# A change to a kernel

A Trainium2 kernel in raw Bass. Each change is traced through the code before it is run; then its result is given, and at the end why.

## The inputs

The reference program's inputs, by name, type and shape:

~~~text
L0_attn_x: float32 [2, 1024, 128]
L0_attn_Wq: float32 [128, 128]
L0_attn_Wk: float32 [128, 128]
L0_attn_Wv: float32 [128, 128]
L0_attn_Wo: float32 [128, 128]
L0_attn_Wd: float32 [1, 128]
L0_attn_bd: float32 [1]
L0_attn_out_scale: float32 [1]
L0_ffn_routers: float32 [4, 128, 16]
L0_ffn_W1: float32 [16, 128, 512]
L0_ffn_W2: float32 [16, 512, 128]
L1_attn_W_ctrl: float32 [128, 864]
L1_attn_b_ctrl: float32 [864]
L1_attn_W_block: float32 [64, 2, 2]
L1_attn_qconv_w: float32 [128, 4]
L1_attn_kconv_w: float32 [128, 4]
L1_attn_vconv_w: float32 [128, 4]
L1_attn_rms_m_w: float32 [8]
L1_attn_rms_v_w: float32 [128]
L1_attn_W_out: float32 [256, 128]
L1_attn_b_out: float32 [128]
L1_ffn_router_w: float32 [8, 128]
L1_ffn_router_b: float32 [8]
L1_ffn_expert_w: float32 [8, 128, 128]
L1_ffn_expert_b: float32 [8, 128]
~~~

## The kernel

This version passes the check below. Parts that the changes do not touch are left out, as marked.

~~~python
import math
import concourse.bass as bass
from concourse import mybir
from contextlib import ExitStack
F32 = mybir.dt.float32
BF16 = mybir.dt.bfloat16
I32 = mybir.dt.int32
ALU = mybir.AluOpType
ACT = mybir.ActivationFunctionType
AX_X = mybir.AxisListType.X
def build(nc, ins, out):
    x_in = ins["L0_attn_x"]
    B, S, D = x_in.shape
    P = 128
    N = B * S
    NT = N // P
    TB = S // P
# ... lines 18 to 23 left out
    G = 4
    NG = NT // G
# ... lines 26 to 28 left out
    E1 = ins["L1_ffn_expert_w"].shape[0]
    HD = ins["L1_attn_rms_m_w"].shape[0]
    H = D // HD
    K = ins["L1_attn_qconv_w"].shape[1]
    NCTRL = ins["L1_attn_W_ctrl"].shape[1]
    sizes = [D, D // 2, D, D, D, D, H, H, D]
    OFF = [sum(sizes[:n]) for n in range(len(sizes) + 1)]
    HS = 2
    HP = H // HS
    DP = D // HS
    CH = P // HS
    C = N // CH
    NC = S // C
    CB = 512 // C
    SB = 512 // DP
    XN = 2 * HD * HP * HD
    QR = 4
    JP = P // DP
    CG = 4
    NCG = NC // CG
    VL = 16
# ... lines 50 to 72 stand in the diff
    with ExitStack() as ctx:
        def sb(name, shape, dt=F32):
            return ctx.enter_context(nc.sbuf_tensor(name, shape, dt))
        def sem(name):
            return ctx.enter_context(nc.semaphore(name))
        PS = ctx.enter_context(nc.psum_tensor("PS", [P, 8, 512], F32))
        W1s = sb("W1s", [P, E * FF])
        W2s = sb("W2s", [P, E * FC * D])
        xres = sb("xres", [P, NT, D])
        xrow = sb("xrow", [P, NT, XW])
        xcur = xrow[:, :, 0:D]
# ... lines 84 to 92 left out
        ident = sb("ident", [P, P])
# ... lines 94 to 97 left out
        after = sb("after", [P, P])
# ... lines 99 to 117 left out
        mx = sb("mx", [P, NT])
# ... lines 119 to 143 left out
        ebias = ew_raw[:, 0:G, :]
# ... lines 145 to 153 left out
        obias = sb("obias", [P, D])
# ... lines 155 to 158 left out
        wmcol = sb("wmcol", [P, 1])
        wvcol = sb("wvcol", [P, 2])
        wo_m = sb("wo_m", [P, D])
        wo_v = sb("wo_v", [P, 2, D])
        headsel = sb("headsel", [P, H])
        headmean = sb("headmean", [P, H])
        headof = sb("headof", [P, H])
        headin = sb("headin", [P, HP])
        perm = sb("perm", [P, P])
        seqmean = sb("seqmean", [P, B])
        eps_col = sb("eps_col", [P, 1])
        eps_kq = sb("eps_kq", [P, 1])
        ones_row = sb("ones_row", [1, P])
        abraw = sb("abraw", [P, C, 2 * HP])
        ab = sb("ab", [P, C, 2 * HP])
        nstd = wraw[:, :, :].rearrange("p n d -> p (n d)").rearrange("p (n m) -> p n m", n=2)
        pred = ex[:, :, :].rearrange("p t e -> p (t e)")[:, 0:2 * HD * HP].rearrange("p (c h) -> p c h", h=HP)
        scratch = plane_tmp[:, :]
        vprod = wT[:, :, :].rearrange("p n d -> p (n d)")[:, 0:8 * VC].rearrange("p (r i q c) -> p r i q c", r=2, i=2, q=2)
        yprod = scratch[:, 0:4 * VC].rearrange("p (r i c) -> p r i c", r=2, i=2)
# ... lines 179 to 185 stand in the diff
        rev1 = rev[:, E - E1:E]
        U = 2 * S
        u = [W1s[:, n * U:(n + 1) * U] for n in range(4)] + [W2s[:, n * U:(n + 1) * U] for n in range(4)]
# ... lines 189 to 197 left out
        Mt = mpl.rearrange("p r i (t c) -> p r i t c", t=VL)
        Zt = zneg.rearrange("p r (t c) -> p r t c", t=VL)
        Kc = qT[:, :].rearrange("p (t h i) -> p t h i", t=C, h=HP)
        Qc = kT[:, :].rearrange("p (t h i) -> p t h i", t=C, h=HP)
        Vc = vtok[:, :, :].rearrange("p t d -> p (t d)").rearrange("p (t h i) -> p t h i", t=C, h=HP)
# ... lines 203 to 209 left out
        qeffT = u[4].rearrange("p (t c) -> p t c", t=C)
        olocT = swt[:, :, :].rearrange("p b (t c) -> p (b t) c", c=CH)
        PT = qT[:, 0:HD * CH].rearrange("p (i c) -> p i c", i=HD)
# ... lines 213 to 219 stand in the diff
        vT = u[7].rearrange("p (r t) -> p r t", r=2)
        vsq = slotbuf[:, 0:U].rearrange("p (r t) -> p r t", r=2)
        vstd, vinv = mx[:, :].rearrange("p (b t) -> p b t", b=B), first
        scaled = u[6].rearrange("p (n e o) -> p n e o", n=2, e=E1)
        oT = u[2]
        osq = wdec[:, :, :].rearrange("p b t -> p (b t)")
        ostd = ex[:, :, :].rearrange("p t e -> p (t e)")
        oinv = rt[:, :, :].rearrange("p t e -> p (t e)")
        oinvx = u[0]
        mT = u[1]
        selT = abraw[:, :, :].rearrange("p t h -> p (t h)")
# ... lines 231 to 285 left out
        ld_ebias = sem("ld_ebias")
# ... lines 287 to 293 left out
        pd_ev = sem("pd_ev")
# ... lines 295 to 309 left out
        sel_ready = sem("sel_ready")
        selT_mm = sem("selT_mm")
        selT_ev = sem("selT_ev")
# ... lines 313 to 316 left out
        rT_ev = sem("rT_ev")
        trans_mm = sem("trans_mm")
        trans_ev = sem("trans_ev")
        bd_ready = sem("bd_ready")
        s0_ready = sem("s0_ready")
        z_ready = sem("z_ready")
        scan_mm = [sem(f"scan_mm{b}") for b in range(B)]
        s_ready = [sem(f"s_ready{b}") for b in range(B)]
        bds_ready = sem("bds_ready")
        corr_mm = sem("corr_mm")
        y1_mm = sem("y1_mm")
        y1_ev = sem("y1_ev")
        ysum_mm = sem("ysum_mm")
        ysum_ev = sem("ysum_ev")
# ... lines 331 to 337 stand in the diff
        vstd_ready = sem("vstd_ready")
        vinv_ready = sem("vinv_ready")
        vp_mm = sem("vp_mm")
# ... lines 341 to 348 stand in the diff
        oms_mm = sem("oms_mm")
        ostd_ready = sem("ostd_ready")
        oinv_ready = sem("oinv_ready")
        oinvx_ready = sem("oinvx_ready")
        oinv_tr = sem("oinv_tr")
        m_ready = sem("m_ready")
        out_mm = sem("out_mm")
        x3_ready = sem("x3_ready")
        block = ctx.enter_context(nc.Block())
        LD_L1 = 16 * (4 + 2 * 3 + 6 * B + HS * HD + 2 * HS + 3)
# ... lines 359 to 370 left out
        def _(sp):
            for g in range(NG):
                sp.dma_start(xres[:, g * G:(g + 1) * G, :], x_tiles[:, g * G:(g + 1) * G, :]).then_inc(ld_x[g], 16)
# ... lines 374 to 446 left out
        def _(pool):
            seq = [0]
            def step(ins_):
                seq[0] += 1
                ins_.then_inc(pool_seq, 1)
                pool.wait_ge(pool_seq, seq[0])
# ... lines 453 to 532 left out
            def vec_join(m, z, m0, z0, m_out, z_out, n, op):
                for r in range(2):
                    seq[0] += 1
                    pool.tensor_tensor(vprod[:, r, :, :, 0:n], m[:, r, :, :].unsqueeze(2).to_broadcast([P, 2, 2, n]),
                                       m0, ALU.mult).then_inc(pool_seq, 1)
                step(pool.tensor_tensor(yprod[:, :, :, 0:n], m, z0.unsqueeze(1).to_broadcast([P, 2, 2, n]), ALU.mult))
                seq[0] += 1
                pool.tensor_tensor(m_out, vprod[:, :, 0, :, 0:n], vprod[:, :, 1, :, 0:n], ALU.add).then_inc(pool_seq, 1)
                step(pool.tensor_tensor(ysum[:, :, 0:n], yprod[:, :, 0, 0:n], yprod[:, :, 1, 0:n], ALU.add))
                return pool.tensor_tensor(z_out, ysum[:, :, 0:n], z, op)
# ... lines 543 to 545 left out
            def squared_lengths(n):
# ... lines 547 to 550 left out
                pool.tensor_tensor(nstd[:, n, :], sq[:, :, 0], sq[:, :, 1], ALU.add).then_inc(len2_ready, 1)
            pool.wait_ge(sincos, 2)
            step(pool.tensor_tensor(cosp, cosp, cosp, ALU.mult))
            pool.tensor_scalar(cosp, cosp, -2.0, 1.0, ALU.mult, ALU.add).then_inc(cos_ready, 1)
# ... lines 555 to 568 left out
            for t in range(C):
# ... lines 570 to 574 left out
                if t < 4:
# ... lines 576 to 581 left out
                    if t == 3:
                        step(pool.tensor_scalar(Zt[:, :, 0, :], Zt[:, :, 0, :], -1.0, None, ALU.mult))
                elif t < 4 + VSTEPS:
                    for v in range(1 + (t - 4) * (VL - 1) // VSTEPS, 1 + (t - 3) * (VL - 1) // VSTEPS):
# ... lines 586 to 596 stand in the diff
                for b in range(B):
                    pool.wait_ge(s_ready[b], CG * (g + 1) - 1)
                    c0 = b * NC + g * CG
                    pool.tensor_tensor(BDS[:, g % 2, b, :, :].rearrange("p c (j h) -> p (c j) h", h=HP),
# ... lines 601 to 606 stand in the diff
            def step(ins_):
                seq[0] += 1
                ins_.then_inc(dve_seq, 1)
                dve.wait_ge(dve_seq, seq[0])
            def norm_mean(n, g):
                tt = slice(g * G, (g + 1) * G)
                if n == 0:
                    dve.wait_ge(ld_x[g], 16)
                else:
                    dve.wait_ge(ld_tok[g], 16 * L)
                    dve.wait_ge(attn_added, B * (TB // G))
# ... lines 618 to 622 left out
            def norm_var(n, g):
                tt = slice(g * G, (g + 1) * G)
# ... lines 625 to 627 left out
                dve.tensor_scalar(stat[:, 1, tt], stat[:, 1, tt], 1.0 / D, 1e-5, ALU.mult, ALU.add).then_inc(ln_var, 1)
            def norm_scale(n, g):
                tt = slice(g * G, (g + 1) * G)
# ... lines 631 to 646 left out
            def route(l):
# ... lines 648 to 650 left out
                if l == 0:
                    dve.tensor_scalar(ldec[:, 0, :], lg[:, :, E], bd[:, 0:1], None, ALU.add).then_inc(dec_eps, 1)
# ... lines 653 to 817 left out
            def expert_sum(g):
                tt = slice(g * G, (g + 1) * G)
                dve.wait_ge(ysum_mm, (g + 1) * G)
                dve.tensor_tensor(xres[:, tt, :], xres[:, tt, :], PS[:, 6 + g % 2, :].rearrange("p (t d) -> p t d", t=G),
                                  ALU.add).then_inc(ysum_ev, 1)
            def route2():
                dve.tensor_tensor(lg1[:, 0, :, :], bank()[:, 0:NT * E1].rearrange("p (t e) -> p t e", t=NT),
                              rb1[:, :].unsqueeze(1).to_broadcast([P, NT, E1]), ALU.add).then_inc(pd_ev, 1)
                dve.wait_ge(pd_ev, job[0])
# ... lines 827 to 830 left out
            def choose2():
# ... lines 832 to 840 left out
                dve.tensor_tensor(sel[:, :, 0:E1], lg1[:, 0, :, :], wprob[:, :].unsqueeze(2).to_broadcast([P, NT, E1]),
                                  ALU.mult).then_inc(sel_ready, 1)
                dve.wait_ge(sel_ready, 1)
            for t in range(C):
# ... lines 845 to 857 left out
                elif t == ROUTE_AT + 2:
                    choose2()
                elif t in SUM_AT:
                    expert_sum(SUM_AT.index(t))
# ... lines 862 to 864 left out
                dve.tensor_tensor(xn, aX, tmp, ALU.subtract).then_inc(x_new, 1)
                dve.wait_ge(x_new, t + 1)
            def vec_start(k):
# ... lines 868 to 886 stand in the diff
                if n % 2 == 0:
                    step(dve.tensor_tensor(t4, Mt[:, r, i, :, :], y0[:, i, :].unsqueeze(1).to_broadcast([P, VL, VC]), ALU.mult))
                elif i == 0:
                    step(dve.tensor_tensor(Zt[:, r, :, :], Zt[:, r, :, :], t4, ALU.add))
                else:
                    dve.tensor_tensor(vT[:, r, :].rearrange("p (c t) -> p t c", t=VL), Zt[:, r, :, :], t4,
                                      ALU.add).then_inc(v_ready, 1)
                    dve.wait_ge(v_ready, r + 1)
            for k in range(VEARLY):
                vec_start(k)
            dve.wait_ge(trans_ev, 5)
            for b in range(B):
                dve.tensor_tensor(BD[:, 0, b, :, :].rearrange("p c (i h) -> p c i h", h=HP),
# ... lines 900 to 943 stand in the diff
                src = PS[:, half, :].rearrange("p (c t) -> p c t", t=C)
                cc = slice(half * (CH // NG), (half + 1) * (CH // NG))
                dve.tensor_tensor(oT[:, half * 512:(half + 1) * 512].rearrange("p (c t) -> p c t", t=C), src,
                                  olocT[:, :, cc].rearrange("p t c -> p c t"), ALU.add).then_inc(o_ready, 1)
            def lengths(n):
                half = ORDER[n]
                dve.wait_ge(ostd_ready, n + 1)
                dve.reciprocal(oinv[:, half * G * H:(half + 1) * G * H],
                               ostd[:, half * G * H:(half + 1) * G * H]).then_inc(oinv_ready, 1)
            def normed(n):
                half = ORDER[n]
# ... lines 955 to 985 stand in the diff
        @block.scalar
        def _(act):
            def norm_squares(n, g):
                act.wait_ge(centred, n * NG + g + 1)
                act.activation(xT[:, g * 512:(g + 1) * 512].rearrange("p (t d) -> p t d", t=G),
                               xcur[:, g * G:(g + 1) * G, :], ACT.Square).then_inc(squared, 1)
            def norm_roots(n, g):
                tt = slice(g * G, (g + 1) * G)
                act.wait_ge(ln_var, n * NG + g + 1)
                act.activation(stat[:, 2, tt], stat[:, 1, tt], ACT.Sqrt).then_inc(ln_std, 1)
            def tokens_T(l, g):
                act.wait_ge(xt_tr, l * NG + g + 1)
                act.activation(xT[:, g * 512:(g + 1) * 512], PS[:, g % 2, :], ACT.Copy).then_inc(xt_ready, 1)
# ... lines 999 to 1003 left out
            def qkv():
                for n in range(3 * NG):
# ... lines 1006 to 1012 left out
                    act.activation(dst, bank, ACT.Copy).then_inc(qkv_ready, 1)
            def attention(b):
                for j in reversed(range(TB)):
# ... lines 1016 to 1019 left out
                    act.activation(wdec[:, n % 2, 0:w], dist[:, S - w:S], ACT.Exp,
                                   scale=ldec[:, 2, b * TB + j:b * TB + j + 1]).then_inc(decay_w, 1)
                act.wait_ge(ret_mm, (b + 1) * TB)
                for h in range(S // 512):
                    if b:
                        act.wait_ge(proj_mm, b * (TB // G))
                    act.activation(retT[:, h * 512:(h + 1) * 512], PS[:, 4 + h, :], ACT.Copy).then_inc(ret_ev, 1)
            def tile_act(l, i, c):
# ... lines 1028 to 1034 left out
                if c >= 2:
# ... lines 1036 to 1040 left out
                    act.activation(yring[:, r, :], PS[:, 4 + c % 2, 0:D], ACT.Copy,
                                   scale=slot_w[:, r:r + 1]).then_inc(y_ev, 1)
# ... lines 1043 to 1088 left out
            def lengths(n):
                act.wait_ge(len2_ready, n + 1)
                act.activation(nstd[:, n, :], nstd[:, n, :], ACT.Sqrt, bias=eps_kq[:, 0:1]).then_inc(len_ready, 1)
# ... lines 1092 to 1123 left out
            for g in range(NG):
                act.activation(Vc[:, g * SB:(g + 1) * SB, :, :].rearrange("p t h i -> p (t h i)"), bank(), ACT.Copy).then_inc(pa_ev, 1)
            plane(2, zneg[:, 0, :], ACT.Silu)
            plane(3, zneg[:, 1, :], ACT.Silu)
            def reads_evac(g):
# ... lines 1129 to 1131 left out
                tt = slice(g * G, (g + 1) * G)
# ... lines 1133 to 1136 left out
                o.then_inc(rT_ev, 1)
            act.wait_ge(ab_ready, 1)
            act.wait_ge(xstate0, 1)
            def expert_scale(n):
                t = n // 2
                if t >= 2:
                    act.wait_ge(ysum_mm, t - 1)
                act.wait_ge(y1_mm, t + 1)
                act.wait_ge(sel_ready, 1)
                for e in range(n % 2 * (E1 // 2), (n % 2 + 1) * (E1 // 2)):
                    o = act.activation(scaled[:, t % 2, e, :], PS[:, 4 + e // 4, e % 4 * D:(e % 4 + 1) * D], ACT.Copy,
                                       scale=sel[:, t, e:e + 1])
                if n % 2:
                    o.then_inc(y1_ev, 1)
            for t in range(C):
# ... lines 1152 to 1159 left out
                if 2 <= t < 2 + NG:
                    g = t - 2
                    act.wait_ge(gate_mm, g + 1)
                    act.activation(gate[:, g * G:(g + 1) * G, :].rearrange("p t d -> p (t d)"), PS[:, 7, :],
                                   ACT.Sigmoid).then_inc(gate_ev, 1)
                if t == ROUTE_AT + 1:
                    act.wait_ge(sh1, 1)
                    act.activation(lg1[:, 2, :, :], lg1[:, 1, :, :], ACT.Exp).then_inc(ex1, 1)
                for n in HALVES_AT[t]:
# ... lines 1169 to 1175 stand in the diff
            for n in range(2):
                act.wait_ge(trans_mm, 2 + n)
                bank = PS[:, 1 + n, :].rearrange("p (i q c) -> p q i c", q=HS, c=CH)
                for q in range(HS):
                    act.activation(PT[part_rows(q), 4 * n:4 * n + 4, :], bank[part_rows(0), q, :, :], ACT.Copy).then_inc(trans_ev, 1)
            act.wait_ge(trans_mm, 4)
            act.activation(QT.rearrange("p (m j) c -> p j m c", j=JP), PS[:, 0, :].rearrange("p (j m c) -> p j m c", j=JP, c=CH),
# ... lines 1183 to 1189 stand in the diff
                act.wait_ge(vinv_ready, 1)
                g = ORDER[half]
                for t in range(g * G, (g + 1) * G):
# ... lines 1193 to 1217 stand in the diff
                act.activation(osq[:, half * 512:(half + 1) * 512], oT[:, half * 512:(half + 1) * 512],
                               ACT.Square).then_inc(osq_ready, 1)
# ... lines 1220 to 1226 stand in the diff
                act.wait_ge(oinv_ready, n + 1)
# ... lines 1228 to 1245 stand in the diff
                if l % L == 0:
                    pe.wait_ge(layer_x, l // L * NG + g + 1)
                else:
# ... lines 1249 to 1251 left out
                for t in range(G):
                    m = pe.transpose(PS[:, g % 2, t * P:(t + 1) * P], xcur[:, g * G + t, :], ident[:, :])
# ... lines 1254 to 1445 left out
            for t in range(NT):
                m = pe.matmul(o[:, t * E1:(t + 1) * E1], xT[:, t * P:(t + 1) * P], rw1[:, :], start=True, stop=True)
            m.then_inc(pd_mm, 1)
            pe.wait_ge(pa_ev, C_EV)
            def experts(t):
                if t:
                    pe.wait_ge(y1_ev, t)
                for n in range(E1 * D // 512):
                    m = pe.matmul(PS[:, 4 + n, :], xT[:, t * P:(t + 1) * P], ewT[:, n * 512:(n + 1) * 512],
                                  start=True, stop=True)
                m.then_inc(y1_mm, 1)
            def expert_sum(t):
# ... lines 1458 to 1471 stand in the diff
                pe.wait_ge(ysum_ev, NG - 1)
                for m in range(HD // JP):
                    o = pe.transpose(PS[:, 6, m * P:(m + 1) * P],
                                     x[:, HD + m * JP:HD + (m + 1) * JP, :, :].rearrange("p j h i -> p (j h i)"), ident[:, :])
                o.then_inc(trans_mm, 1)
                pe.wait_ge(rT_ev, C // G - 1)
                for n in range(2):
                    for i in range(4):
# ... lines 1480 to 1486 stand in the diff
                        cols = slice(j * 512 // JP, (j + 1) * 512 // JP)
                        o = pe.matmul(PS[part_rows(q), 0, cols], perm[:, j * DP:(j + 1) * DP],
                                      QT0[:, q, :, :].rearrange("p m c -> p (m c)"), start=True, stop=True)
                o.then_inc(trans_mm, 1)
            def reads(t):
                g = t // G
                if t % G == 0 and g >= 4:
                    pe.wait_ge(rT_ev, g - 3)
                pe.wait_ge(r_ready, t + 1)
                for i in range(HD):
                    m = pe.matmul(PS[:, g % 4, (t % G) * P:(t % G + 1) * P],
                                  qX[t % QR].rearrange("p c h i -> p (c h) i")[:, :, i], ident[:, :],
                                  start=(i == 0), stop=(i == HD - 1))
                m.then_inc(rT_mm, 1)
            experts(0)
            for t in range(C):
                if t < NG:
                    if t:
                        pe.wait_ge(gate_ev, t)
                    for n in range(G):
                        tt = t * G + n
                        pe.matmul(PS[:, 7, n * D:(n + 1) * D], xT[:, tt * P:(tt + 1) * P], wc[:, OFF[8]:OFF[9]],
                                  start=True, stop=False)
# ... lines 1510 to 1538 stand in the diff
                    else:
                        pe.wait_ge(bds_last, b + 1)
                ch = b * NC + c
                for q in range(HS):
# ... lines 1543 to 1568 stand in the diff
                    pe.wait_ge(bd_first, B)
                elif c % CG == 0:
                    pe.wait_ge(bd_ready, c // CG)
                for b in range(B):
                    pe.wait_ge(s_ready[b], c)
                    for q in range(HS):
# ... lines 1575 to 1632 stand in the diff
_INS = ["L0_attn_x", "L0_attn_Wq", "L0_attn_Wk", "L0_attn_Wv", "L0_attn_Wo", "L0_attn_Wd", "L0_attn_bd",
        "L0_attn_out_scale", "L0_ffn_routers", "L0_ffn_W1", "L0_ffn_W2", "L1_attn_W_ctrl", "L1_attn_b_ctrl",
        "L1_attn_W_block", "L1_attn_qconv_w", "L1_attn_kconv_w", "L1_attn_vconv_w", "L1_attn_rms_m_w",
# ... lines 1636 to 1657 left out
~~~

## The check

Each version is built for the chip and then run in the instruction-level simulator with its race detector on. The run must end, and the outputs must be finite and agree with the reference within bounds. A version can fail by a data race, a semaphore race, a deadlock, NaN or inf, wrong values, a read of memory that it has not written, or a refusal by the build. The simulator fills memory that was never written with NaN and refuses most reads of bytes that still belong to an earlier tile.

## Change 1, to the kernel above

~~~diff
--- before.py
+++ after.py
@@ -50,23 +50,28 @@
     VC = S // VL
     VP = VC // 2
     ORDER = (0, 2, 1, 3)
-    BIAS_AT = range(1, 1 + NG)
-    VEARLY, VSTART, VPER = 12, 1, 2
+    LAG = 5
+    VQ = VP // 2
+    VEARLY, VPER = 4, 2
+    VFILL = 1 + -(-(VQ - 1 - VEARLY) // VPER)
+    VFINAL = VFILL + 2
+    VADD = VFINAL + 9
+    VSUM, VINV = VADD + 1, VADD + 4
+    VPROJ = VINV + 1
+    READS_AT = NC // 2 + LAG + 1
+    LEN_AT, TURN_AT, PROJ_AT = READS_AT + 2, READS_AT + 5, READS_AT + 7
     ROUTE_AT = 1
     HALVES_AT = [(), (), (), ()] + [(2 * t - 8, 2 * t - 7) for t in range(4, 8)] + [(t,) for t in range(8, C)]
     EXPERTS_AT = {5: 1, 6: 2, 7: 3, 8: 4, **{2 * t - 1: t for t in range(5, NT)}}
     SUMS_AT = {5: 0, 6: 1, 7: 2, **{2 * t + 2: t for t in range(3, NT - 1)}}
-    SELT_AT = 9
+    SELT_AT = 4
     BK_AT = 3
     VSTEPS = C - 8
-    VODD = VSTART + -(-(VP - 1 - VEARLY) // VPER)
-    VFINAL = VODD + 1
-    VSUM, VINV = VFINAL + 10, VFINAL + 12
-    VPROJ = VINV + 1
     U_EV = 4 * NG + 3 * 2
     V_EV = U_EV + 2 * NG
     C_EV = V_EV + 2 * 2
-    assert B * NC * HS == P and B * (D // 2) == P and OFF[-1] == NCTRL and VPROJ + NG < NC
+    assert B * NC * HS == P and B * (D // 2) == P and OFF[-1] == NCTRL
+    assert VPROJ + 2 * NG < NC and PROJ_AT + 1 < NC
     assert D == P and (NS - PRE) % R == 0 and PRE > R
     xs_dram = [nc.dram_tensor(f"sorted_x{l}", [NS * P, XW], F32, kind="Internal") for l in range(L)]
     y_dram = nc.dram_tensor("results", [N + NS * P, D], F32, kind="Internal")
@@ -179,7 +184,9 @@
         ysum = scratch[:, 4 * VC:6 * VC].rearrange("p (r c) -> p r c", r=2)
         mpair = scratch[:, 6 * VC:6 * VC + 4 * VP].rearrange("p (r i c) -> p r i c", r=2, i=2)
         zpair = scratch[:, 8 * VC:8 * VC + 2 * VP].rearrange("p (r c) -> p r c", r=2)
-        yodd = scratch[:, 9 * VC:9 * VC + 2 * VP].rearrange("p (r c) -> p r c", r=2)
+        yfill = scratch[:, 9 * VC:9 * VC + 2 * VP].rearrange("p (r c) -> p r c", r=2)
+        mquad = scratch[:, 10 * VC:10 * VC + 4 * VQ].rearrange("p (r i c) -> p r i c", r=2, i=2)
+        zquad = scratch[:, 11 * VC:11 * VC + 2 * VQ].rearrange("p (r c) -> p r c", r=2)
         y0 = sb("y0", [P, 2, VC])
         lg1 = tcmpbuf[:, :].rearrange("p (n t e) -> p n t e", n=4, e=E1)
         sel = selbuf[:, :].rearrange("p (t e) -> p t e", t=NT)
@@ -213,7 +220,7 @@
         QT = qT[:, HD * CH:2 * HD * CH].rearrange("p (j c) -> p j c", j=HD)
         QT0 = u[2][:, 0:HD * CH].rearrange("p (q m c) -> p q m c", q=HS, c=CH)
         Sall = kT[:, 0:HD * CH].rearrange("p (c j) -> p c j", j=HD)
-        BD = u[0][:, 0:2 * B * CG * DP].rearrange("p (n b c m) -> p n b c m", n=2, b=B, c=CG)
+        BD = u[3][:, U // 2:U // 2 + 2 * B * CG * DP].rearrange("p (n b c m) -> p n b c m", n=2, b=B, c=CG)
         BDS = u[3][:, 0:2 * B * CG * DP].rearrange("p (n b c m) -> p n b c m", n=2, b=B, c=CG)
         gate = u[5].rearrange("p (t d) -> p t d", d=D)
         vproj = u[6].rearrange("p (t d) -> p t d", d=D)
@@ -331,7 +338,6 @@
         o_ready = sem("o_ready")
         planes_ready = sem("planes_ready")
         vec_done = sem("vec_done")
-        y0_ready = sem("y0_ready")
         v_ready = sem("v_ready")
         vsq_ready = sem("vsq_ready")
         vms_mm = sem("vms_mm")
@@ -341,8 +347,8 @@
         vp_ev = sem("vp_ev")
         gate_mm = sem("gate_mm")
         gate_ev = sem("gate_ev")
-        eb_mm = sem("eb_mm")
-        eb_ev = sem("eb_ev")
+        vadd_ready = sem("vadd_ready")
+        xg_ready = sem("xg_ready")
         bd_first = sem("bd_first")
         bds_last = sem("bds_last")
         osq_ready = sem("osq_ready")
@@ -586,11 +592,21 @@
                         vec_step(v)
                 elif t == 4 + VSTEPS:
                     m, z = Mt[:, :, :, VL - 1, :], Zt[:, :, VL - 1, :]
-                    vec_join(m[:, :, :, 1::2], z[:, :, 1::2], m[:, :, :, 0::2], z[:, :, 0::2], mpair, zpair, VP,
+                    step(vec_join(m[:, :, :, 1::2], z[:, :, 1::2], m[:, :, :, 0::2], z[:, :, 0::2], mpair, zpair, VP, ALU.add))
+                elif t == 5 + VSTEPS:
+                    vec_join(mpair[:, :, :, 1::2], zpair[:, :, 1::2], mpair[:, :, :, 0::2], zpair[:, :, 0::2], mquad, zquad, VQ,
                              ALU.add).then_inc(vec_done, 1)
             pool.wait_ge(r_ready, C)
             step(pool.memset(Sall[:, 0:1, :], 0.0))
             pool.memset(Sall[:, NC:NC + 1, :], 0.0).then_inc(s0_ready, 1)
+            def result_base(n):
+                tt = slice(ORDER[n] * G, (ORDER[n] + 1) * G)
+                pool.wait_ge(vp_ev, n + 1)
+                pool.wait_ge(ysum_ev, NG)
+                pool.wait_ge(gate_ev, NG)
+                step(pool.tensor_tensor(vproj[:, tt, :], vproj[:, tt, :], obias[:, :].unsqueeze(1).to_broadcast([P, G, D]), ALU.add))
+                step(pool.tensor_tensor(vproj[:, tt, :], vproj[:, tt, :], gate[:, tt, :], ALU.mult))
+                pool.tensor_tensor(xres[:, tt, :], xres[:, tt, :], vproj[:, tt, :], ALU.add).then_inc(xg_ready, 1)
             for g in range(NCG - 1):
                 if g >= 2:
                     pool.wait_ge(corr_mm, B * CG * (g - 1))
@@ -601,6 +617,8 @@
                                        Sall[:, c0:c0 + CG, :].rearrange("p c j -> p (c j)").unsqueeze(2).to_broadcast([P, CG * HD, HP]),
                                        headin[:, :].unsqueeze(1).to_broadcast([P, CG * HD, HP]),
                                        ALU.mult).then_inc(bds_ready, 1)
+            for n in range(NG):
+                result_base(n)
         @block.vector
         def _(dve):
             seq = [0]
@@ -868,19 +886,21 @@
                 if k == 0:
                     step(dve.memset(y0[:, :, 0], 0.0))
                     dve.wait_ge(vec_done, 1)
-                step(dve.scalar_tensor_tensor(out=y0[:, :, 2 * k + 2], in0=mpair[:, :, 0, k], scalar=y0[:, 0, 2 * k:2 * k + 1],
-                                              in1=zpair[:, :, k], op0=ALU.mult, op1=ALU.add))
-                step(dve.scalar_tensor_tensor(out=y0[:, :, 2 * k + 2], in0=mpair[:, :, 1, k], scalar=y0[:, 1, 2 * k:2 * k + 1],
-                                              in1=y0[:, :, 2 * k + 2], op0=ALU.mult, op1=ALU.add))
-            def vec_odd():
-                m, z = Mt[:, :, :, VL - 1, 0::2], Zt[:, :, VL - 1, 0::2]
+                a, c = 4 * k, 4 * k + 4
+                step(dve.scalar_tensor_tensor(out=y0[:, :, c], in0=mquad[:, :, 0, k], scalar=y0[:, 0, a:a + 1],
+                                              in1=zquad[:, :, k], op0=ALU.mult, op1=ALU.add))
+                step(dve.scalar_tensor_tensor(out=y0[:, :, c], in0=mquad[:, :, 1, k], scalar=y0[:, 1, a:a + 1],
+                                              in1=y0[:, :, c], op0=ALU.mult, op1=ALU.add))
+            def vec_fill(stride):
+                if stride == 4:
+                    n, m, z = VQ, mpair[:, :, :, 0::2], zpair[:, :, 0::2]
+                else:
+                    n, m, z = VP, Mt[:, :, :, VL - 1, 0::2], Zt[:, :, VL - 1, 0::2]
+                to = y0[:, :, stride // 2::stride]
                 for i in range(2):
-                    step(dve.tensor_tensor(yodd, m[:, :, i, :], y0[:, i, 0::2].unsqueeze(1).to_broadcast([P, 2, VP]), ALU.mult))
-                    o = dve.tensor_tensor(y0[:, :, 1::2], yodd, z if i == 0 else y0[:, :, 1::2], ALU.add)
-                    if i == 0:
-                        step(o)
-                o.then_inc(y0_ready, 1)
-                dve.wait_ge(y0_ready, 1)
+                    step(dve.tensor_tensor(yfill[:, :, 0:n], m[:, :, i, :],
+                                           y0[:, i, 0::stride].unsqueeze(1).to_broadcast([P, 2, n]), ALU.mult))
+                    step(dve.tensor_tensor(to, yfill[:, :, 0:n], z if i == 0 else to, ALU.add))
             def vec_final(n):
                 r, i = n // 4, n // 2 % 2
                 t4 = sinp.rearrange("p (t c) -> p t c", t=VL)
@@ -900,44 +920,10 @@
                                   PT[:, :, b * NC:b * NC + CG].rearrange("p i c -> p c i").unsqueeze(3).to_broadcast([P, CG, HD, HP]),
                                   headin[:, :].unsqueeze(1).unsqueeze(1).to_broadcast([P, CG, HD, HP]),
                                   ALU.mult).then_inc(bd_first, 1)
-            def expert_bias(g):
-                tt = slice(g * G, (g + 1) * G)
-                dve.wait_ge(eb_mm, g + 1)
-                dve.tensor_tensor(xres[:, tt, :], xres[:, tt, :], PS[:, g, :].rearrange("p (t d) -> p t d", t=G),
-                                  ALU.add).then_inc(eb_ev, 1)
-                dve.wait_ge(eb_ev, g + 1)
             dve.wait_ge(trans_ev, 6)
             dve.wait_ge(s0_ready, 1)
             for b in range(B):
                 dve.tensor_copy(Sall[:, b * NC + 1, :], QT[:, :, b * NC]).then_inc(s_ready[b], 1)
-            expert_sum(NG - 1)
-            dve.wait_ge(ysum_ev, NG)
-            for c in range(1, NC - 1):
-                for b in range(B):
-                    dve.wait_ge(scan_mm[b], c)
-                    dve.tensor_tensor(Sall[:, b * NC + c + 1, :], PS[:, 4 + b, 0:HD], QT[:, :, b * NC + c],
-                                      ALU.add).then_inc(s_ready[b], 1)
-                if c - 1 in BIAS_AT:
-                    expert_bias(BIAS_AT.index(c - 1))
-                for k in range(VEARLY + VPER * (c - VSTART), VEARLY + VPER * (c - VSTART + 1)):
-                    if VEARLY <= k < VP - 1:
-                        vec_start(k)
-                if c == VODD:
-                    vec_odd()
-                if VFINAL <= c < VFINAL + 8:
-                    vec_final(c - VFINAL)
-                if c == VINV:
-                    dve.wait_ge(vstd_ready, 1)
-                    dve.reciprocal(vinv[:, :], mx[:, :]).then_inc(vinv_ready, 1)
-            g = NCG - 1
-            dve.wait_ge(corr_mm, B * CG * (g - 1))
-            for b in range(B):
-                dve.wait_ge(s_ready[b], NC - 1)
-                c0 = b * NC + g * CG
-                dve.tensor_tensor(BDS[:, g % 2, b, :, :].rearrange("p c (j h) -> p (c j) h", h=HP),
-                                  Sall[:, c0:c0 + CG, :].rearrange("p c j -> p (c j)").unsqueeze(2).to_broadcast([P, CG * HD, HP]),
-                                  headin[:, :].unsqueeze(1).to_broadcast([P, CG * HD, HP]),
-                                  ALU.mult).then_inc(bds_last, 1)
             def reads(n):
                 half = ORDER[n]
                 dve.wait_ge(corr_mm, B * (NC // 2 if half % 2 == 0 else NC))
@@ -955,31 +941,59 @@
                 dve.wait_ge(o_ready, n + 1)
                 dve.wait_ge(oinv_tr, n + 1)
                 cols = slice(half * 512, (half + 1) * 512)
-                dve.scalar_tensor_tensor(out=mT[:, cols], in0=oT[:, cols], scalar=wmcol[:, 0:1], in1=PS[:, 6 + n % 2, :],
+                dve.scalar_tensor_tensor(out=mT[:, cols], in0=oT[:, cols], scalar=wmcol[:, 0:1], in1=PS[:, half, :],
                                          op0=ALU.mult, op1=ALU.mult).then_inc(m_ready, 1)
             def result(n):
                 half = ORDER[n]
                 tt = slice(half * G, (half + 1) * G)
                 dve.wait_ge(out_mm, n + 1)
-                dve.wait_ge(vp_ev, NG)
-                dve.wait_ge(gate_ev, NG)
-                step(dve.tensor_tensor(xcur[:, tt, :], PS[:, half, :].rearrange("p (t d) -> p t d", t=G),
-                                       vproj[:, tt, :], ALU.add))
-                step(dve.tensor_tensor(xcur[:, tt, :], xcur[:, tt, :], gate[:, tt, :], ALU.mult))
+                dve.wait_ge(xg_ready, n + 1)
+                step(dve.tensor_tensor(xcur[:, tt, :], PS[:, half, :].rearrange("p (t d) -> p t d", t=G), gate[:, tt, :], ALU.mult))
                 dve.tensor_tensor(xres[:, tt, :], xres[:, tt, :], xcur[:, tt, :], ALU.add).then_inc(x3_ready, 1)
-            reads(0)
-            reads(1)
-            lengths(0)
+            for c in range(1, NC - 1):
+                for b in range(B):
+                    dve.wait_ge(scan_mm[b], c)
+                    dve.tensor_tensor(Sall[:, b * NC + c + 1, :], PS[:, 4 + b, 0:HD], QT[:, :, b * NC + c],
+                                      ALU.add).then_inc(s_ready[b], 1)
+                for k in range(VEARLY + VPER * (c - 1), VEARLY + VPER * c):
+                    if k < VQ - 1:
+                        vec_start(k)
+                if c == VFILL:
+                    vec_fill(4)
+                    vec_fill(2)
+                elif c == VFILL + 1:
+                    expert_sum(NG - 1)
+                elif VFINAL <= c < VFINAL + 8:
+                    vec_final(c - VFINAL)
+                elif c == VADD:
+                    dve.wait_ge(vsq_ready, 2)
+                    dve.tensor_tensor(vsq[:, 0, :], vsq[:, 0, :], vsq[:, 1, :], ALU.add).then_inc(vadd_ready, 1)
+                elif c == VINV:
+                    dve.wait_ge(vstd_ready, 1)
+                    dve.reciprocal(vinv[:, :], mx[:, :]).then_inc(vinv_ready, 1)
+                for n in range(2):
+                    if c == READS_AT + n:
+                        reads(n)
+                    elif c == LEN_AT + n:
+                        lengths(n)
+                    elif c == TURN_AT + n:
+                        normed(n)
+            g = NCG - 1
+            dve.wait_ge(corr_mm, B * CG * (g - 1))
+            for b in range(B):
+                dve.wait_ge(s_ready[b], NC - 1)
+                c0 = b * NC + g * CG
+                dve.tensor_tensor(BDS[:, g % 2, b, :, :].rearrange("p c (j h) -> p (c j) h", h=HP),
+                                  Sall[:, c0:c0 + CG, :].rearrange("p c j -> p (c j)").unsqueeze(2).to_broadcast([P, CG * HD, HP]),
+                                  headin[:, :].unsqueeze(1).to_broadcast([P, CG * HD, HP]),
+                                  ALU.mult).then_inc(bds_last, 1)
             reads(2)
-            lengths(1)
             reads(3)
-            normed(0)
             lengths(2)
-            normed(1)
             lengths(3)
             result(0)
+            result(1)
             normed(2)
-            result(1)
             normed(3)
             result(2)
             result(3)
@@ -1169,7 +1183,7 @@
                     expert_scale(n)
                 if t == SELT_AT:
                     act.wait_ge(selT_mm, 1)
-                    act.activation(selT, PS[:, 7, :], ACT.Copy).then_inc(selT_ev, 1)
+                    act.activation(selT, PS[:, 6, :], ACT.Copy).then_inc(selT_ev, 1)
             act.wait_ge(trans_mm, 1)
             act.activation(QT0.rearrange("p q m c -> p m q c"), PS[:, 6, :].rearrange("p (m q c) -> p m q c", q=HS, c=CH),
                            ACT.Copy).then_inc(trans_ev, 1)
@@ -1183,7 +1197,6 @@
                            ACT.Copy).then_inc(trans_ev, 1)
             reads_evac(C // G - 1)
             act.wait_ge(trans_ev, 6)
-            VSQ_G = NCG - 1 - NG // 2
             PTb = PT.rearrange("p i (b c) -> p b c i", b=B)
             def vec_proj(half):
                 act.wait_ge(vp_mm, half + 1)
@@ -1193,25 +1206,6 @@
                     o = act.activation(vproj[:, t, :], PS[:, 6 + half % 2, t % G * D:(t % G + 1) * D],
                                        ACT.Copy, scale=vinv[:, t:t + 1])
                 o.then_inc(vp_ev, 1)
-            for g in range(1, NCG):
-                if g >= 2:
-                    for b in range(B):
-                        act.wait_ge(scan_mm[b], CG * (g - 1) - 1)
-                for h in range(HP):
-                    o = act.activation(BD[:, g % 2, :, :, h::HP], PTb[:, :, g * CG:(g + 1) * CG, :],
-                                       ACT.Copy, scale=headin[:, h:h + 1])
-                o.then_inc(bd_ready, 1)
-                if g == VSQ_G:
-                    for r in range(2):
-                        act.wait_ge(v_ready, r + 1)
-                        act.activation(vsq[:, r, :], vT[:, r, :], ACT.Square).then_inc(vsq_ready, 1)
-                    act.wait_ge(vms_mm, 1)
-                    act.activation(vstd[:, :], PS[:, 6, 0:NT].rearrange("p (t b) -> p b t", b=B), ACT.Sqrt,
-                                   bias=eps_col[:, 0:1]).then_inc(vstd_ready, 1)
-                elif g > VSQ_G:
-                    half = 2 * (g - VSQ_G - 1)
-                    vec_proj(half)
-                    vec_proj(half + 1)
             def squares(n):
                 half = ORDER[n]
                 act.wait_ge(o_ready, n + 1)
@@ -1220,7 +1214,7 @@
             def roots(n):
                 half = ORDER[n]
                 act.wait_ge(oms_mm, n + 1)
-                act.activation(ostd[:, half * G * H:(half + 1) * G * H], PS[:, 4 + n % 2, 0:G * H], ACT.Sqrt,
+                act.activation(ostd[:, half * G * H:(half + 1) * G * H], PS[:, half, 0:G * H], ACT.Sqrt,
                                bias=eps_col[:, 0:1]).then_inc(ostd_ready, 1)
             def spread(n):
                 half = ORDER[n]
@@ -1228,18 +1222,45 @@
                 act.activation(oinvx[:, half * 512:(half + 1) * 512].rearrange("p (n j h) -> p n j h", j=HD, h=HP),
                                oinv[:, half * G * H:(half + 1) * G * H].rearrange("p (n h) -> p n h", h=HP)
                                .unsqueeze(2).to_broadcast([P, G * HS, HD, HP]), ACT.Copy).then_inc(oinvx_ready, 1)
+            def blocks(g):
+                if g >= 2:
+                    for b in range(B):
+                        act.wait_ge(scan_mm[b], CG * (g - 1) - 1)
+                for h in range(HP):
+                    o = act.activation(BD[:, g % 2, :, :, h::HP], PTb[:, :, g * CG:(g + 1) * CG, :],
+                                       ACT.Copy, scale=headin[:, h:h + 1])
+                o.then_inc(bd_ready, 1)
+            def vec_square(r):
+                act.wait_ge(v_ready, r + 1)
+                act.activation(vsq[:, r, :], vT[:, r, :], ACT.Square).then_inc(vsq_ready, 1)
+            blocks(1)
+            blocks(2)
+            blocks(3)
+            vec_square(0)
+            blocks(4)
+            vec_square(1)
+            blocks(5)
+            act.wait_ge(vms_mm, 1)
+            act.activation(vstd[:, :], PS[:, 6, 0:NT].rearrange("p (t b) -> p b t", b=B), ACT.Sqrt,
+                           bias=eps_col[:, 0:1]).then_inc(vstd_ready, 1)
+            blocks(6)
+            vec_proj(0)
             squares(0)
+            blocks(7)
+            squares(1)
+            vec_proj(1)
             roots(0)
-            squares(1)
             spread(0)
             roots(1)
-            squares(2)
+            vec_proj(2)
             spread(1)
-            roots(2)
-            squares(3)
-            spread(2)
-            roots(3)
-            spread(3)
+            vec_proj(3)
+            for n in range(2, NG):
+                squares(n)
+            for n in range(2, NG):
+                roots(n)
+            for n in range(2, NG):
+                spread(n)
         @block.tensor
         def _(pe):
             def tokens_T(l, g):
@@ -1458,14 +1479,17 @@
                 pe.wait_ge(y1_ev, t + 1)
                 g, n = t // G, t % G
                 if t == 0:
-                    pe.wait_ge(pd_ev, dj[0])
+                    pe.wait_ge(selT_ev, 1)
+                    pe.wait_ge(ld_ebias, 16 * G)
                 if n == 0 and g >= 2:
                     pe.wait_ge(ysum_ev, g - 1)
                 if n == 0 and g == 1:
-                    pe.wait_ge(selT_ev, 1)
+                    pe.wait_ge(gate_ev, NG)
+                o = PS[:, 6 + g % 2, n * D:(n + 1) * D]
                 for e in range(E1):
-                    m = pe.matmul(PS[:, 6 + g % 2, n * D:(n + 1) * D], ident[:, :], scaled[:, t % 2, e, :], start=(e == 0), stop=(e == E1 - 1))
-                m.then_inc(ysum_mm, 1)
+                    pe.matmul(o, ident[:, :], scaled[:, t % 2, e, :], start=(e == 0), stop=False)
+                rows = slice(n * 32, n * 32 + 32)
+                pe.matmul(o, selT[rows, g * P:(g + 1) * P], ebias[rows, n, :], start=False, stop=True).then_inc(ysum_mm, 1)
             def transitions():
                 pe.wait_ge(x_new, C)
                 x = X[C % 2]
@@ -1480,7 +1504,6 @@
                         o = pe.transpose(PS[part_rows(0), 1 + n, i * P:(i + 1) * P],
                                          x.rearrange("p c h i -> p (c h) i")[:, 0:DP, n * 4 + i], ident[:, :])
                     o.then_inc(trans_mm, 1)
-                expert_sum(NT - 1)
                 pe.wait_ge(trans_ev, 1)
                 for q in range(HS):
                     for j in range(JP):
@@ -1510,29 +1533,25 @@
                         m = pe.matmul(PS[:, 7, n * D:(n + 1) * D], ones_row[0:1, :], ogbias[0:1, :],
                                       start=False, stop=True)
                     m.then_inc(gate_mm, 1)
+                if t == SELT_AT:
+                    pe.wait_ge(sel_ready, 1)
+                    pe.wait_ge(pd_ev, dj[0])
+                    for g in range(NG):
+                        m = pe.transpose(PS[:, 6, g * P:(g + 1) * P], sel[:, g * G:(g + 1) * G, :].rearrange("p t e -> p (t e)"),
+                                         ident[:, :])
+                    m.then_inc(selT_mm, 1)
                 if t in EXPERTS_AT:
                     experts(EXPERTS_AT[t])
                 if t in SUMS_AT:
                     expert_sum(SUMS_AT[t])
-                if t == SELT_AT:
-                    pe.wait_ge(gate_ev, NG)
-                    for g in range(NG):
-                        m = pe.transpose(PS[:, 7, g * P:(g + 1) * P], sel[:, g * G:(g + 1) * G, :].rearrange("p t e -> p (t e)"),
-                                         ident[:, :])
-                    m.then_inc(selT_mm, 1)
-                if t == C - 1:
-                    transitions()
-                reads(t)
-            def expert_bias(g):
-                if g == 0:
-                    pe.wait_ge(ld_ebias, 16 * G)
-                    pe.wait_ge(rT_ev, C // G)
-                pe.matmul(PS[:, g, :], selT[:, g * P:(g + 1) * P], ebias.rearrange("p t o -> p (t o)"),
-                          start=True, stop=True).then_inc(eb_mm, 1)
+                if t < C - 1:
+                    reads(t)
+            transitions()
+            expert_sum(NT - 1)
             def correct(b, c):
                 g = c // CG
                 if c == 0 and b == 0:
-                    pe.wait_ge(eb_ev, NG)
+                    pe.wait_ge(rT_ev, C // G)
                 if c % CG == 0:
                     if g < NCG - 1:
                         pe.wait_ge(bds_ready, B * g + b + 1)
@@ -1543,26 +1562,49 @@
                     m = pe.matmul(PS[part_rows(q), ch // CB, (ch % CB) * C:(ch % CB + 1) * C], BDS[part_rows(q), g % 2, b, c % CG, :],
                                   qeffT[part_rows(q), :, ch], start=True, stop=True)
                 m.then_inc(corr_mm, 1)
-            def vec_squares():
-                pe.wait_ge(vsq_ready, 2)
-                for t in range(TB):
-                    for r in range(2):
-                        m = pe.matmul(PS[:, 6, t * B:(t + 1) * B], vsq[:, r, t * P:(t + 1) * P], seqmean[:, :],
-                                      start=(r == 0), stop=(r == 1))
-                m.then_inc(vms_mm, 1)
-            def vec_proj(n):
+            def vec_squares(tiles):
+                pe.wait_ge(vadd_ready, 1)
+                pe.wait_ge(ysum_ev, NG)
+                for t in tiles:
+                    m = pe.matmul(PS[:, 6, t * B:(t + 1) * B], vsq[:, 0, t * P:(t + 1) * P], seqmean[:, :], start=True, stop=True)
+                if t == TB - 1:
+                    m.then_inc(vms_mm, 1)
+            def vec_proj(n, tiles):
                 if n == 0:
                     pe.wait_ge(vstd_ready, 1)
                 if n >= 2:
                     pe.wait_ge(vp_ev, n - 1)
                 b = n % 2
                 half = slice(b * 64, (b + 1) * 64)
-                for t in range(G):
+                for t in tiles:
                     tb = ORDER[n] % 2 * G + t
                     for r in range(2):
                         m = pe.matmul(PS[:, 6 + b, t * D:(t + 1) * D], vT[half, r, tb * P:(tb + 1) * P], wo_v[half, r, :],
                                       start=(r == 0), stop=(r == 1))
-                m.then_inc(vp_mm, 1)
+                if t == G - 1:
+                    m.then_inc(vp_mm, 1)
+            def mean_squares(n):
+                half = ORDER[n]
+                pe.wait_ge(osq_ready, n + 1)
+                for t in range(G):
+                    tt = half * G + t
+                    m = pe.matmul(PS[:, half, t * H:(t + 1) * H], osq[:, tt * P:(tt + 1) * P], headmean[:, :],
+                                  start=True, stop=True)
+                m.then_inc(oms_mm, 1)
+            def turn(n):
+                half = ORDER[n]
+                pe.wait_ge(oinvx_ready, n + 1)
+                for t in range(G):
+                    tt = half * G + t
+                    m = pe.transpose(PS[:, half, t * P:(t + 1) * P], oinvx[:, tt * P:(tt + 1) * P], ident[:, :])
+                m.then_inc(oinv_tr, 1)
+            def project(n):
+                half = ORDER[n]
+                pe.wait_ge(m_ready, n + 1)
+                for t in range(G):
+                    tt = half * G + t
+                    m = pe.matmul(PS[:, half, t * D:(t + 1) * D], mT[:, tt * P:(tt + 1) * P], wo_m[:, :], start=True, stop=True)
+                m.then_inc(out_mm, 1)
             pe.wait_ge(trans_ev, 6)
             for c in range(1, NC - 1):
                 if c == 1:
@@ -1575,58 +1617,28 @@
                         m = pe.matmul(PS[part_rows(q), 4 + b, 0:HD], BD[part_rows(q), (c // CG) % 2, b, c % CG, :],
                                       Sall[part_rows(q), b * NC + c, :], start=True, stop=True)
                     m.then_inc(scan_mm[b], 1)
-                    if c >= 2 * CG:
-                        correct(b, c - 2 * CG)
-                if c in BIAS_AT:
-                    expert_bias(BIAS_AT.index(c))
-                if c == VSUM:
-                    vec_squares()
-                if VPROJ <= c < VPROJ + NG:
-                    vec_proj(c - VPROJ)
-            for c in range(NC - 1 - 2 * CG, NC):
+                    if c >= LAG:
+                        correct(b, c - LAG)
+                if c == 1:
+                    reads(C - 1)
+                if VSUM <= c < VSUM + 2:
+                    vec_squares(range((c - VSUM) * TB // 2, (c - VSUM + 1) * TB // 2))
+                if VPROJ <= c < VPROJ + 2 * NG:
+                    n, k = (c - VPROJ) // 2, (c - VPROJ) % 2
+                    vec_proj(n, range(k * G // 2, (k + 1) * G // 2))
+                for n in range(2):
+                    if c == READS_AT + 1 + n:
+                        mean_squares(n)
+                    elif c == TURN_AT - 1 + n:
+                        turn(n)
+                    elif c == PROJ_AT + n - 1:
+                        project(n)
+            for c in range(NC - 1 - LAG, NC):
                 for b in range(B):
                     correct(b, c)
-            for b in range(B):
-                pe.wait_ge(s_ready[b], NC - 1)
-            def mean_squares(n):
-                half = ORDER[n]
-                pe.wait_ge(osq_ready, n + 1)
-                if n >= 2:
-                    pe.wait_ge(ostd_ready, n - 1)
-                for t in range(G):
-                    tt = half * G + t
-                    m = pe.matmul(PS[:, 4 + n % 2, t * H:(t + 1) * H], osq[:, tt * P:(tt + 1) * P], headmean[:, :],
-                                  start=True, stop=True)
-                m.then_inc(oms_mm, 1)
-            def turn(n):
-                half = ORDER[n]
-                if n == 0:
-                    pe.wait_ge(vp_ev, NG)
-                pe.wait_ge(oinvx_ready, n + 1)
-                if n >= 2:
-                    pe.wait_ge(m_ready, n - 1)
-                for t in range(G):
-                    tt = half * G + t
-                    m = pe.transpose(PS[:, 6 + n % 2, t * P:(t + 1) * P], oinvx[:, tt * P:(tt + 1) * P], ident[:, :])
-                m.then_inc(oinv_tr, 1)
-            def project(n):
-                half = ORDER[n]
-                pe.wait_ge(m_ready, n + 1)
-                for t in range(G):
-                    tt = half * G + t
-                    o = PS[:, half, t * D:(t + 1) * D]
-                    pe.matmul(o, mT[:, tt * P:(tt + 1) * P], wo_m[:, :], start=True, stop=False)
-                    m = pe.matmul(o, ones_row[0:1, :], obias[0:1, :], start=False, stop=True)
-                m.then_inc(out_mm, 1)
-            mean_squares(0)
-            mean_squares(1)
-            turn(0)
             mean_squares(2)
-            turn(1)
-            project(0)
             mean_squares(3)
             turn(2)
-            project(1)
             turn(3)
             project(2)
             project(3)
~~~

### Trace

1. Hunks in order.
- Constants: LAG=5, VQ, VFILL, VFINAL, VADD, VSUM, VINV, VPROJ, READS_AT, LEN_AT, TURN_AT, PROJ_AT; SELT_AT 9→4; new assert.
- scratch: yfill, mquad, zquad.
- BD moves from u[0] to the upper half of u[3].
- Semaphores: y0_ready, eb_mm, eb_ev out; vadd_ready, xg_ready in.
- Pool: second vec_join; result_base writes vproj, xres.
- DVE: vec_start by fours, vec_fill; expert_bias out; scan loop takes reads, lengths, normed; normed reads bank `half`; result shortened.
- ACT: selT from bank 6; roots from bank `half`; new order.
- PE: bias matmul inside expert_sum; sel transpose to bank 6; reads(C-1) moved into the scan; vec_squares, vec_proj split; mean_squares, turn, project on bank `half`.

2. Sizes. `B * (D // 2) == P` gives B=2, so NC=32, CH=64, DP=64. Banks `ch // CB` for 64 chunks over banks 0 to 3 give CB=16, C=32, S=1024, N=2048, NT=16, TB=8, NG=4, NCG=8, VC=64, VP=32, VQ=16, U=2048.
VFILL=1+ceil(11/2)=7, VFINAL=9, VADD=18, VSUM=19, VINV=22, VPROJ=23, READS_AT=22, LEN_AT=24, TURN_AT=27, PROJ_AT=29. The assert reads 31<32 and 30<32 and holds. The loop runs c=1 to 30; vec_proj takes c=23 to 30, all eight halves.

3. Space. BD has 2·2·4·64=1024 elements at u[3][1024:2048]; BDS holds 0:1024; disjoint. zquad ends at 11·64+32=736 of scratch, up from 640; the size of plane_tmp is left out. Earlier users of u[3] are left out as well.

4. vec_start: k=0..3 early, then k=4,5 at c=1 up to k=14 at c=6, writing y0 columns 4 to 60. vec_fill(4) at c=7 writes 2::4 from mpair[0::2]; vec_fill(2) writes the odd columns. mpair is ordered by the pool `step` followed by vec_done, which k=0 awaits. Every fill is stepped.

5. expert_sum on PE, the new matmul: `rows = slice(n * 32, n * 32 + 32)`, `selT[rows, g * P:(g + 1) * P]`, `ebias[rows, n, :]`. The transpose of four tiles filling 128 columns gives sel a width of 32, so row block n of selT is tile n. For n=0..3 both operands start at partitions 0, 32, 64, 96, with K=32 and M=128. The Trainium skill, "TensorE: Matmul & The Clock Gate", allows tile positions at 0/32/64/96 matching the operands' start partitions, so the operands are legal by that page. That ebias block (rows n, column n) holds the bias follows from the old single matmul over `p (t o)`, which needed a block diagonal.

6. Does that matmul collide in PSUM? It writes the same bank and columns as the eight full-array matmuls issued just before it, with no wait between. The next call starts with `pe.wait_ge(y1_ev, t + 1)`, an increment that ACT makes. The Trainium skill, "PSUM — Partial Sum Buffer", says two TensorE writes from different row tiles of one tiling mode into one bank and quadrant collide. Here a 32-row matmul of `expert_sum(0)` to `expert_sum(14)` neighbours only 128-row matmuls whose rows include its own; two 32-row matmuls are separated by eight full ones. The measured case is not met. Accumulation flags: e==0 starts, eight further matmuls add, the last stops.

7. Bank 6 at t=4. The transpose waits on sel_ready and `pd_ev, dj[0]`, the wait that expert_sum(0) used for this bank. ACT at t=4 runs expert_scale(0),(1), needing y1_mm 1 from experts(0), then copies selT. expert_sum(0) at t=5 waits selT_ev 1. Bank 7 at g=1 waits `gate_ev, NG`. choose2 runs at DVE t=3, before anything PE owes at t=4. selT aliases abraw; ACT has passed `ab_ready` before its loop, though the reader of abraw is left out.

8. reads(31) now runs at c=1, after transitions. g=7, bank 3; `rT_ev, 4` was awaited at t=28. ACT reaches `reads_evac(C // G - 1)` after the sixth trans_ev and before blocks(1). PE at c=1 needs bd_first and s_ready from DVE only, so reads(31) is issued; blocks(1) is needed at c=4. correct(0,0) at c=5 waits rT_ev 8 before writing bank 0. PE order: transitions, expert_sum(15) (bank 7, needs y1_ev 16 from the ACT loop), then trans_ev 6. No cycle. qX is read later than before; its aliases are left out. Pool's BDS writes wait s_ready≥3, which follows scan c=2, issued after reads(31).

9. Deadlock in the scan? correct(b, c-5): group g first at c=4g+5 needs bds_ready 2g+b+1; pool needs s_ready 4g+3 and, for g≥2, corr_mm 8(g-1), reached at c=4g. Met. Group 6 is needed at c=29; c-5 ends at 25; the tail starts at 26.
ACT order against PE: blocks(4) needed at c=16, behind vec_square(0) (v_ready 1 at DVE c=12). blocks(5) needed at 20, behind vec_square(1) (DVE c=16). vms_mm comes at c=20; blocks(6) needed at 24. blocks(7) is needed at c=28, behind vec_proj(0) (vp_mm 1 at c=24, vinv at DVE 22) and squares(0).
mean_squares(0) at PE c=23 needs osq_ready 1. On ACT, squares(0) stands after vec_proj(0), which begins `act.wait_ge(vp_mm, half + 1)`.

10. Following that. vec_proj on PE at c=23: n=0, k=0, tiles range(0,2); the last t is 1, and `if t == G - 1` fails, so vp_mm is not incremented. Next in the same trip, `c == READS_AT + 1 + n` holds for n=0 (23), so mean_squares(0) is issued with `pe.wait_ge(osq_ready, n + 1)`. The second half of vec_proj(0), the only source of vp_mm=1, is issued at c=24, behind that wait. On ACT the order is `blocks(6)`, `vec_proj(0)`, `squares(0)`; the only increment of osq_ready is in squares. So PE waits for osq_ready≥1, ACT waits for vp_mm≥1 before squares(0), and vp_mm needs PE past its wait. This cycle holds on every schedule.

11. Remaining places before c=23. vec_squares writes bank 6 after ysum_ev 4 (DVE c=8) and trans_ev 6; vec_proj(0) waits vstd_ready before overwriting it. The VADD add waits vsq_ready 2. DVE reads(0) at c=22 needs corr_mm 32, reached at PE c=20; it reads bank 0 while corrections write banks 1 and 3. oT in u[2] overwrites QT0, finished at trans_mm 4. Past the cycle: result_base follows the BDS loop, and oinvx no longer aliases BD; none of that is reached.

12. Weighing. The cycle of step 10 is certain from printed lines. Earlier risks are only possible: a conflict or refusal on the 32-row bias matmul, and aliases in lines left out (u[3], abraw, scratch). None is shown by the printed code. The forecast is that the build succeeds and the run stops at PE trip c=23, with PE on osq_ready and ACT on vp_mm.

Verdict before the run: it deadlocks (chance of passing: 2 in 100).

### Result

The version failed with a data race.

~~~text
PsumBankConflict: PSUM bank conflict (core 0): PE WRITE(PS) and the earlier PE WRITE(PS) both use PSUM bank 6, partitions 0-31, and nothing orders them: the earlier instruction is PE instruction #1882 and engine PE is only synchronized with PE instructions through #1873. PSUM collision: two Tensor Engine matmuls from different row tiles (stationary operands at SBUF partitions 0 and 32, tiling mode 32x128) write the same PSUM bank quadrant (partitions 0-127 and 0-127) without ordering. The PE array runs different row tiles of one tiling mode concurrently; on trn2 this is NRT error 1004 (PSUM_COLLISION) at 4 or more fp32 columns per matmul and silently wrong sums at 1-2 columns.
Prior Instruction I-7253 :  PE Matmult out=[dt.float32@PS_set+3072:[[4096, 128], [1, 128]]] in=[dt.float32@ew_raw_set:[[1024, 32], [1, 128]], dt.float32@abraw_set:[[512, 32], [1, 128]]] start_tensor_calc=False stop_tensor_calc=True tile_size=(32, 128) tile_position=(0, 0)  update:S[ysum_mm]++1
Current Instruction I-7275 :  PE Matmult out=[dt.float32@PS_set+3200:[[4096, 128], [1, 128]]] in=[dt.float32@ew_raw_set+32896:[[1024, 32], [1, 128]], dt.float32@abraw_set+16384:[[512, 32], [1, 128]]] start_tensor_calc=False stop_tensor_calc=True tile_size=(32, 128) tile_position=(32, 0)  update:S[ysum_mm]++1
~~~

## Trying a fix

PE instruction #1882, the bias matmul of `expert_sum(1)`, uses rows 32-63. The earlier one, of `expert_sum(0)`, uses rows 0-31. Both write bank 6, and the eight full-array matmuls between them supply no completion wait, so step 6 dismissed the pair wrongly. The line with `selT[rows, ...]` set it off. A repair can order the row tiles or avoid them. The old bias matmul used all 128 rows of `ebias`, so that block is block-diagonal, and full rows with column block `n` give the same sum.

Step 10's cycle stands behind this, and a second one follows it: DVE trip 24 needs `roots(0)`, ACT holds that behind `vec_proj(1)`, and its `vp_mm` comes at PE trip 26. ACT can issue squares, roots and spreads before those projections.

~~~diff
--- before.py
+++ after.py
@@ -1245,14 +1245,14 @@
                            bias=eps_col[:, 0:1]).then_inc(vstd_ready, 1)
             blocks(6)
+            squares(0)
+            roots(0)
+            squares(1)
             vec_proj(0)
-            squares(0)
             blocks(7)
-            squares(1)
+            roots(1)
+            spread(0)
+            spread(1)
             vec_proj(1)
-            roots(0)
-            spread(0)
-            roots(1)
             vec_proj(2)
-            spread(1)
             vec_proj(3)
             for n in range(2, NG):
@@ -1489,6 +1489,5 @@
                 for e in range(E1):
                     pe.matmul(o, ident[:, :], scaled[:, t % 2, e, :], start=(e == 0), stop=False)
-                rows = slice(n * 32, n * 32 + 32)
-                pe.matmul(o, selT[rows, g * P:(g + 1) * P], ebias[rows, n, :], start=False, stop=True).then_inc(ysum_mm, 1)
+                pe.matmul(o, selT[:, g * P:(g + 1) * P], ebias[:, n, :], start=False, stop=True).then_inc(ysum_mm, 1)
             def transitions():
                 pe.wait_ge(x_new, C)
~~~

Every matmul of the expert sum now spans the whole array, so no two row tiles meet in banks 6 and 7. On ACT, both squares precede the mean squares of PE trips 23 and 24, both roots precede DVE trips 24 and 25, and both spreads precede turns 26 and 27. `vec_proj(0)` and `vec_proj(1)` still precede PE trips 27 and 29. What remains open is whether Pool may read `obias` on all partitions, and the aliases of `u[3]`, `abraw` and `scratch` in left-out lines. Chance of passing: 62 in 100.

The patched version passed the check.

The pass confirms that the two hunks suffice together; neither ran alone, and nothing ran on a chip. The patch cures the collision, gives up 32-row bias matmuls and reorders ACT.

Corrections: "#1882" is the earlier matmul, of `expert_sum(0)`. Besides "the eight", `reads(5)` and `experts(2)` lie between. "roots and spreads before" is too wide: `vec_proj(1)` need follow only `roots(0)` of these. The lines that fill `ebias` are left out; that it is block-diagonal is inferred from the removed 128-row matmul, whose result was right for four tiles at once.

## Why change 1 failed

The message gives the deciding rule: different row tiles of one tiling mode that write one bank quadrant need an ordering. The Trainium skill, "PSUM — Partial Sum Buffer", leaves it to software. Before the change, one 128-row bias matmul per bank avoided row tiles.

Harm on a chip is not shown: the check flags the pair because no completion wait orders it, and no run on a chip tested whether the 128-row matmuls in between keep the two row tiles apart.

The trace in hindsight. Step 6 found the place and closed it wrongly: "two 32-row matmuls are separated by eight full ones. The measured case is not met." It took distance in the PE queue for an ordering without tracing a semaphore from one bias matmul's `ysum_mm` increment to the next. The printed `if t >= 2` in `expert_scale`, with its `act.wait_ge(ysum_mm, t - 1)`, shows that the chain reaches sum t−2 only, while n = 0 to 3 share bank `6 + g % 2`. Step 12 therefore ranked a fault at c=23 above one met at t=6, and its "None is shown by the printed code" is false for the bias matmul: the row slices and the waits that leave the pair unordered are printed.

The cycle of step 10 recounts correctly, but no run reached it before it was mended. The trace stopped there and so did not come to the second cycle, through `roots(0)`, or to a third: `turn(1)` at PE trip 27 waits for `spread(1)`, which ACT held behind `vec_proj(2)`, whose `vp_mm` comes at PE trip 28. The patched version has none of the three: its ACT order puts `squares(0)` before `vec_proj(0)`, `roots(0)` before `vec_proj(1)` and `spread(1)` before `vec_proj(2)`.

To carry over. When a change slices matmul operands so that they fall in different row tiles of one tiling mode (here 32-partition blocks) and the outputs share a PSUM bank and quadrant, trace a semaphore chain from each such matmul's completion to the next one in another row tile, or find an explicit drain on PE between the two. Disjoint columns and full-size matmuls in between do not count as ordering for the check.
